# A change to a kernel

A Trainium2 kernel in raw Bass. Each change is traced through the code before it is run; then its result is given, and at the end why.

## The inputs

From the reference program:

~~~python
kernel_name = 'mk_xattn_ffn_d4_seqx_r8_631e70'
~~~

The reference program's inputs, by name, type and shape:

~~~text
x: float32 [64, 64, 128]
ctx_1024: float32 [64, 64, 128]
mask_Bx1xSxS2_ff0: float32 [64, 1, 64, 64]
L0_xattn_wq: float32 [128, 128]
L0_xattn_bq: float32 [128]
L0_xattn_wk: float32 [128, 128]
L0_xattn_bk: float32 [128]
L0_xattn_wv: float32 [128, 128]
L0_xattn_bv: float32 [128]
L0_xattn_wo: float32 [128, 128]
L0_xattn_bo: float32 [128]
L0_xattn_time_decay: float32 []
L0_ffn_router_w: float32 [8, 128]
L0_ffn_w1: float32 [8, 128, 512]
L0_ffn_w2: float32 [8, 512, 128]
L1_ffn_gate_w: float32 [8, 128]
L1_ffn_gate_b: float32 [8]
L1_ffn_W1: float32 [8, 128, 512]
L1_ffn_b1: float32 [8, 512]
L1_ffn_W2: float32 [8, 512, 128]
L1_ffn_b2: float32 [8, 128]
L2_xattn_wq: float32 [128, 16, 8]
L2_xattn_wk: float32 [128, 16, 8]
L2_xattn_wv: float32 [128, 16, 8]
L2_xattn_wo: float32 [16, 8, 128]
L2_ffn_weight: float32 [128, 128]
L2_ffn_bias: float32 [128]
L3_xattn_W_qa: float32 [8, 128, 128]
L3_xattn_b_qa: float32 [8, 128]
L3_xattn_W_ka: float32 [8, 128, 128]
L3_xattn_b_ka: float32 [8, 128]
L3_xattn_W_va: float32 [8, 128, 128]
L3_xattn_b_va: float32 [8, 128]
L3_xattn_W_qt: float32 [8, 128, 128]
L3_xattn_b_qt: float32 [8, 128]
L3_xattn_W_kt: float32 [8, 128, 128]
L3_xattn_b_kt: float32 [8, 128]
L3_xattn_W_vt: float32 [8, 128, 128]
L3_xattn_b_vt: float32 [8, 128]
L3_xattn_W_o: float32 [8, 128, 128]
L3_xattn_b_o: float32 [8, 128]
L3_xattn_W_ffn: float32 [8, 128, 128]
L3_xattn_b_ffn: float32 [8, 128]
L3_xattn_gamma: float32 [8, 128]
L3_xattn_beta: float32 [8, 128]
L3_xattn_gating_factor: float32 [8]
L3_ffn_scale: float32 [128]
L3_ffn_centroids: float32 [8, 128]
L3_ffn_up_w: float32 [8, 128, 512]
L3_ffn_down_w: float32 [8, 256, 128]
~~~

## The kernel

This version passes the check below. Parts that the changes do not touch are left out, as marked.

~~~python
from contextlib import ExitStack
import concourse.bass as bass
from concourse import mybir
ALU = mybir.AluOpType
ACT = mybir.ActivationFunctionType
F32 = mybir.dt.float32
AX_X = mybir.AxisListType.X
NT = 32
NP = 16
SMALL = 2.0 ** -40
NBK = 8
NEG = -1000000000.0
# ... lines 13 to 24 left out
PARTN = 112
RANGE = 3 * PARTN
# ... lines 27 to 41 left out
CST = {"ident": 128, "ones": 128, "tri": 128, "cos": 128, "sin": 128, "dist": 64, "causal": 64, "km8": 4, "km16": 2, "jm": 4, "DS": 128, "DG": 1, "e1": 16, "chunk": 48, "places": 112}
# ... lines 43 to 53 left out
class Eng:
    def __init__(self, e, own):
        self.e, self.own, self.n, self.met, self.prev = e, own, 0, {}, None
    def wait_ge(self, sig, stage, i):
        if i >= 0 and self.met.get(sig.sem.name, 0) < sig.at(stage, i):
            self.met[sig.sem.name] = sig.at(stage, i)
            self.e.wait_ge(sig.sem, sig.at(stage, i))
    def after(self, n):
        if self.met.get(self.own.name, 0) < n:
# ... lines 63 to 68 left out
    def alone(self):
        if self.prev and self.met.get(self.prev[0].name, 0) < self.prev[1]:
# ... lines 71 to 78 left out
def build(nc, x, ctx_in, mask, wsq, rows, consts, wq2, w1a, w2a, w1b, w2b, b1, b2, upw, dnw, out):
    with ExitStack() as es:
# ... lines 81 to 86 left out
        V, S, G, T = nc.vector, nc.scalar, nc.gpsimd, nc.tensor
# ... lines 88 to 96 left out
        K = {"ident": k_ident[:, :]}
# ... lines 98 to 173 left out
        SP["F0"] = (nc.dram_tensor("F0_xbuf", (128 * NS + 8192, RW), F32).ap(), nc.dram_tensor("F0_ybuf", (128 * NS + 128, 128), F32).ap())
        SP["F1"] = (nc.dram_tensor("F1_xbuf", (8192 + 16 * RANGE, RW), F32).ap(), nc.dram_tensor("F1_ybuf", (128 + 16 * RANGE, 128), F32).ap())
        rows_of_tokens = nc.dram_tensor("F1_rows", (128 * NT, 128), F32).ap()
        SP["F3"] = (nc.dram_tensor("F3_xbuf", (128 * NS3, RW3), F32).ap(),)
# ... lines 178 to 183 left out
        b0, b1p, b2p = psum("b0", 512), psum("b1", 512), psum("b2", 512)
        bS = psum("bS", 1024)
        bP = psum("bP", 1024)
        b7 = psum("b7", 512)
        HB = [b2p[:, :], bS[:, 0:512], bS[:, 512:1024], b7[:, :]]
        YB = [bP[:, 0:512], bP[:, 512:1024]]
        ident, ones, tri = K["ident"], K["ones"], K["tri"]
        def centred(t):
            return bP[:, 0:128] if t % 2 and t >= NT - 6 else b7[:, 288:416]
# ... lines 193 to 213 left out
        ld_x = [sig(f"ld_x{q}", 16, A0=1) for q in range(4)]
        ld_mask = sig("ld_mask", 16, A2=1)
# ... lines 216 to 218 left out
        ld_v = [sig(f"ld_v{i}", 16, A1=8) for i in range(4)]
# ... lines 220 to 230 left out
        tl = {L: NT for L in ("A0", "A1", "A2", "A3")}
        pr = {L: NP for L in ("A0", "A1", "A2", "A3")}
        b_vi = sig("b_vi", A0=3)
        b_cb = sig("b_cb", A1=NP, A2=NP)
        b_ve, b_rs = sig("b_ve", **pr), sig("b_rs", **pr)
        b_xn = sig("b_xn", A0=NP, A1=NP, A3=NP)
        b_T, b_Tc, b_On = (sig(n, **pr) for n in ("b_T", "b_Tc", "b_On"))
        b_V, b_nm = sig("b_V", A0=NP, A2=NP, A3=NP), sig("b_nm", A1=NP)
        b_Kx, b_Vc, b_xr = (sig(n, A0=NP, A1=NP, A2=NP) for n in ("b_Kx", "b_Vc", "b_xr"))
        b_QK, b_Qc = sig("b_QK", A0=NP, A2=NP), sig("b_Qc", A0=NP, A2=NP)
        b_OT, b_Oc, b_Y = (sig(n, A0=NP, A2=NP, A3=NP) for n in ("b_OT", "b_Oc", "b_Y"))
        b_xb = sig("b_xb", A0=NP)
        b_SC, b_Se, b_ex = (sig(n, **tl) for n in ("b_SC", "b_Se", "b_ex"))
        b_mx, b_sb = (sig(n, A0=NT, A1=NT, A2=NT) for n in ("b_mx", "b_sb"))
        b_Pa, b_Pb, b_Pc, b_Pd, b_AV = (sig(n, **tl) for n in ("b_Pa", "b_Pb", "b_Pc", "b_Pd", "b_AV"))
        c_vi = sig("c_vi", A3=3)
        c_xb, c_ks, c_qs, c_Vt, c_Vc, c_y, c_ve2, c_rs2, c_N, c_Nc, c_Z, c_xz = (
            sig(n, A3=NP) for n in ("c_xb", "c_ks", "c_qs", "c_Vt", "c_Vc", "c_y", "c_ve2", "c_rs2", "c_N", "c_Nc", "c_Z", "c_xz"))
        c_K, c_rk, c_Q, c_rq, c_Kx = (sig(n, A3=2 * NP) for n in ("c_K", "c_rk", "c_Q", "c_rq", "c_Kx"))
# ... lines 250 to 253 left out
        f_rc = sig("f_rc", F0=2, F1=3, F3=2)
# ... lines 255 to 266 left out
        KINDS = {"A0": 0, "A1": 1, "A2": 2, "A3": 3}
        NEXT = {"A0": "F0", "A1": "F1", "A2": "F2", "A3": "F3"}
        def sp_setup(q):
            q.e.dma_start(ident[:, :], consts["ident"]).then_inc(*ld_id.up)
# ... lines 271 to 283 left out
            q.e.dma_start(SP["F0"][0][8192:128 * NS + 8192, :].rearrange("(p r c) d -> p r (c d)", p=128, c=6),
                          zero[:, 0:6 * RW].unsqueeze(1).to_broadcast([128, NS // 6, 6 * RW])).then_inc(*zeroed.up)
            q.e.dma_start(SP["F0"][1][0:128, :], zero[:, 0:128]).then_inc(*zeroed.up)
            q.e.dma_start(SP["F1"][0][8192 + 8 * RANGE:8192 + 16 * RANGE, :].rearrange("(p r) d -> p r d", p=128),
                          zero[:, 0:128].unsqueeze(1).to_broadcast([128, 21, 128])).then_inc(*zeroed.up)
            q.e.dma_start(SP["F1"][1][0:128, :], zero[:, 0:128]).then_inc(*zeroed.up)
            q.e.dma_start(SP["F3"][0].rearrange("(p r) d -> p r d", p=128),
                          zero[:, 8 * RW + 1 - RW3:8 * RW + 1].unsqueeze(1).to_broadcast([128, NS3, RW3])).then_inc(*zeroed.up)
        def sp_values(q, v):
            q.wait_ge(b_Vc, "A1", v - 4)
# ... lines 294 to 338 left out
        def sp_nearest(q, L):
# ... lines 340 to 343 left out
            q.wait_ge(b_AV, "A3", NT - 1)
# ... lines 345 to 348 left out
        def sp_program(e):
# ... lines 350 to 361 left out
            q.e.dma_start(b2r[:, :, :], b2.unsqueeze(0).to_broadcast([128, 8, 128])).then_inc(*ld_bias.up)
# ... lines 363 to 385 left out
        def ring1(i):
            return uni[0:PARTN, 9728 + 512 * (i % 4):10112 + 512 * (i % 4)].rearrange("p (c d) -> p c d", c=3)
        def rows1(i):
            return uni[0:PARTN, 7168 + 512 * (i % 2):7552 + 512 * (i % 2)].rearrange("p (c d) -> p c d", c=3)
# ... lines 390 to 404 left out
        def product_of(B):
            return b7[:, :] if B % 2 else bP[:, 512:1024]
# ... lines 407 to 411 left out
            return int(c >= SLOTS[0])
        def ranks1_at(h):
            n = 16 * (PARTS1[h][1] - PARTS1[h][0])
            return b1p[:, 0:n], b1p[:, n:2 * n], n
        def place1(t):
            at = 8192 + PARTN * t if t < PARTS1[0][1] else PARTN * (t - PARTS1[0][1])
            return uni[:, at:at + PARTN]
        def places1(h):
            t0, t1 = PARTS1[h]
            at = 8192 if h == 0 else PARTN * (t0 - PARTS1[0][1])
            return uni[:, at:at + PARTN * (t1 - t0)].rearrange("p (t n) -> p t n", n=PARTN)
        def expert1(t):
            return rt[:, 2628 + 24 * t:2652 + 24 * t]
        def part3_of(c):
            return int(c >= SLOTS3[0])
        def ranks3_at(h):
            n = 8 * (PARTS3[h][1] - PARTS3[h][0])
            return b1p[:, 256 * h:256 * h + 2 * n], n
        def ranks_at(h):
            n = 8 * (PARTS[h][1] - PARTS[h][0])
            return (b2p, b7)[h][:, 0:2 * n], n
        def tile(t):
# ... lines 434 to 439 stand in the diff
            p.wait_ge(ld_ctx[g // 2], "su", 0)
            p.wait_ge(s_cc, "su", g - 3)
            for j in range(4):
                ins = T.transpose(context(g)[:, 128 * j:128 * j + 128], cin[:, 4 * g + j, :], ident[:, :])
            ins.then_inc(*s_tr.up)
        def pe_setup(p):
            p.wait_ge(ld_id, "su", 0)
            for g in range(2):
                pe_context(p, g)
            p.wait_ge(ld_wa, "su", 0)
            p.wait_ge(s_bv, "su", 0)
            T.matmul(bS[:, 128:256], su[6], w_("L0o"), start=True, stop=True).then_inc(*s_bo.up)
            p.wait_ge(s_cc, "su", 1)
        def pe_sums(p):
            p.wait_ge(ld_rest, "su", 1)
            p.wait_ge(s_in, "su", 0)
            T.matmul(bS[:, 0:8], ones[:, :], csq[:, :], start=True, stop=True)
            T.matmul(bS[:, 256:384], ones[:, :], w_("L2q"), start=True, stop=True)
            T.matmul(bS[:, 384:512], su[7], w_("ffn3"), start=True, stop=True)
            T.matmul(bS[:, 512:640], ones[:, :], su[8], start=True, stop=True)
            T.transpose(bS[:, 640:768], su[5], ident[:, :]).then_inc(*s_sums.up)
        def pe_ranks(p, L, h):
            o, n = ranks_at(h)
# ... lines 463 to 468 stand in the diff
        def pe_choices(p, L):
            HB3 = [b2p, bS[:, 0:512], bS[:, 512:1024]]
            expert = {}
            def turn(g):
                c, n = GROUPS[g]
                pe_turn(p, L, g, n)
            def up(c):
                g = GROUP_OF[c]
                p.wait_ge(f_ec, L, g)
                p.wait_ge(f_wc, L, c)
                p.wait_ge(f_hA, L, c - 3)
                x_ = xT_of(g)[:, 128 * (c - GROUPS[g][0]):][:, 0:128]
                for j in range(4):
                    ins = T.matmul(HB3[c % 3][:, 128 * j:128 * j + 128], hT_of(c)[1][:, 128 * j:128 * j + 128], x_, start=True, stop=True)
                ins.then_inc(*f_up.up)
            def down(c):
                g = GROUP_OF[c]
                k_ = c - GROUPS[g][0]
                p.wait_ge(f_hA, L, c)
                p.wait_ge(f_yo, L, g - 2)
                for j in range(4):
                    ins = T.matmul(YB[g % 2][:, 128 * k_:128 * k_ + 128], hT_of(c)[0][:, 128 * j:128 * j + 128],
                                   big2[:, bass.ds(expert[c] * 512 + 128 * j, 128)], start=j == 0, stop=j == 3)
                ins.then_inc(*f_dn.up)
            p.wait_ge(b_xr, "A0", NP - 1)
# ... lines 494 to 500 stand in the diff
                    h = part_of(i)
                    p.wait_ge(n_tab, L, h)
                    k = i - SLOTS[0] * h
                    expert[i] = nc.tensor.value_load(etF[h][0:1, k:k + 1], min_val=0, max_val=7)
                    if i == SLOTS[0]:
                        turn(GA)
                    if i == GROUPS[g][0] + 1 and g + 1 < NGF and g + 1 != GA:
                        turn(g + 1)
                    up(i)
                if i >= 2:
                    down(i - 2)
        def pe_pairs(p, L, after):
            kind, F = KINDS[L], NEXT[L]
            after()
            def TR(v):
                src = X[:, 2 * v:2 * v + 2, :] if kind == 2 else pxn[v % 2].rearrange("p (i d) -> p i d", i=2)
                if kind == 2:
                    p.wait_ge(b_cb, L, v)
                else:
                    p.wait_ge(b_xn, L, v)
                p.wait_ge(b_Tc, L, v - 1)
                if kind != 1:
                    p.wait_ge(b_xr, L, v - 4)
                for i in range(2):
                    ins = T.transpose(b0[:, 128 * i:128 * i + 128], src[:, i, :], ident[:, :])
                ins.then_inc(*b_T.up)
            def QK(v):
# ... lines 528 to 531 left out
                T.matmul(b1p[:, 0:256], w_(f"L{kind}k"), CT[:, 256 * v:256 * v + 256], start=True, stop=True)
                p.wait_ge(b_Tc, L, v)
                T.matmul(b1p[:, 256:512], w_(f"L{kind}q"), pxT[v % 2], start=True, stop=True).then_inc(*b_QK.up)
            def VP(v):
                rhs = w_(f"L{kind}v")
                p.wait_ge(b_Vc, L, v - 1)
                if kind == 0 and v == HALF // 2 + 6:
                    p.wait_ge(f_rc, "F0", 0)
                for i in range(2):
                    for b in range(2):
                        keys = CT[:, 256 * v + 128 * i + 64 * b:][:, 0:64]
                        for h in range(2):
                            ins = T.matmul(b2p[64 * h:64 * h + 64, 256 * i + 128 * b:][:, 0:128], keys, rhs, start=True, stop=True)
                ins.then_inc(*b_V.up)
            def SC(t):
                v, i = t // 2, t % 2
                kx = pKx[v % 2][:, 512 * i:512 * i + 512].rearrange("p (h k) -> p h k", h=4)
                if kind == 1:
                    p.wait_ge(b_Se, L, t - 1)
                    for j in range(2):
                        T.matmul(bS[:, 512 * j:512 * j + 512].rearrange("p (h k) -> p h k", h=8), same[:, :],
                                 later[:, :].unsqueeze(1).to_broadcast([128, 8, 64]), start=True, stop=False)
# ... lines 554 to 561 left out
                for e in range(2):
                    for jj in range(2):
                        rows_ = slice(64 * jj, 64 * jj + 64)
                        for b in range(2):
                            tk = slice(64 * b, 64 * b + 64)
                            o = bS[tk, 512 * jj + 256 * e:512 * jj + 256 * e + 256].rearrange("p (h k) -> p h k", h=4)
# ... lines 568 to 570 left out
            def PTr(t):
# ... lines 572 to 576 left out
                for h, gone, made in ((0, b_Pc, b_Pa), (1, b_Pd, b_Pb)):
                    p.wait_ge(gone, L, t - 1)
                    for c in range(4 * h, 4 * h + 4):
                        ins = T.transpose(bP[:, 128 * c:128 * c + 128], pS[t % 3][:, 128 * c:128 * c + 128], ident[:, :])
                    ins.then_inc(*made.up)
            def AV(t):
                w, i = t // 2, t % 2
                p.wait_ge(b_Vc, L, w)
                p.wait_ge(b_Pc, L, t)
                p.wait_ge(b_Pd, L, t)
                p.wait_ge(b_On, L, w - 1)
                for c in range(8):
                    for b in range(2):
                        ins = T.matmul(b7[64 * b:64 * b + 64, 144 * i + 18 * c:144 * i + 18 * c + 18],
                                       pPT[t % 2][:, 128 * c + 64 * b:128 * c + 64 * b + 64],
                                       pV[w % 3][:, 288 * i + 144 * b + 18 * c:288 * i + 144 * b + 18 * c + 18], start=True, stop=True)
                ins.then_inc(*b_AV.up)
            def OTr(w):
                p.wait_ge(b_On, L, w)
                p.wait_ge(b_Tc, L, min(w + 3, NP - 1))
                p.wait_ge(b_xr, L, w - 1)
                for i in range(2):
                    ins = T.transpose(b0[:, 256 + 128 * i:384 + 128 * i], pO[w % 2][:, 128 * i:128 * i + 128], ident[:, :])
                ins.then_inc(*b_OT.up)
            def Y(w):
                p.wait_ge(b_Oc, L, w)
                for i in range(2):
                    ins = T.matmul(b0[:, 128 * i:128 * i + 128], pOT[w % 2][:, 128 * i:128 * i + 128], w_(f"L{kind}o"),
                                   start=True, stop=True)
                ins.then_inc(*b_Y.up)
            def XT(t):
                p.wait_ge(t_xn, F, t // 2)
                if kind == 0 or t // 2 + 2 < NP:
                    p.wait_ge(b_On, L, min(t // 2 + 2, NP - 1))
                p.wait_ge(t_lc, F, t // 2 - 1)
                T.transpose((b7, b2p)[kind][:, 288:416], XA[:, t, 0:128], ident[:, :]).then_inc(*t_xT.up)
            def LG(t):
# ... lines 614 to 629 stand in the diff
                    VP((s + 1) // 2)
                if s % 2 and kind != 1 and pair((s - 5) // 2):
                    Y((s - 5) // 2)
                if kind < 2 and tile(s - 8) and not (kind == 1 and s % 2 == 0 and tile(s - 2)):
                    LG(s - 8)
                if kind == 0 and s == HALF + 10:
                    pe_ranks(p, "F0", 0)
                if kind == 1 and s == PARTS1[0][1] + 10:
                    pe_ranks1(p, "F1", 0)
                if kind == 1 and s == PARTS1[1][1] + 11:
                    pe_ranks1(p, "F1", 1)
                if s % 2 == 0 and kind != 1 and pair(s // 2 + 1):
                    TR(s // 2 + 1)
                if tile(s - 2):
                    AV(s - 2)
                if kind == 1 and s % 2 == 0 and tile(s - 2) and tile(s - 8):
                    LG(s - 8)
                if s % 2 == 0 and pair(s // 2 + 1):
                    QK(s // 2 + 1)
                if s % 2 == 0 and kind != 1 and pair(s // 2 - 2):
                    OTr(s // 2 - 2)
                if kind == 1 and s in TABLED1:
# ... lines 652 to 657 left out
        def pe_cross(p, L):
            def TR(v):
# ... lines 660 to 663 left out
                for i in range(2):
                    ins = T.transpose(b0[:, 128 * i:128 * i + 128], xxn[v % 2][:, 128 * i:128 * i + 128], ident[:, :])
                ins.then_inc(*b_T.up)
            def KR(v, g):
# ... lines 668 to 671 left out
                T.matmul(b1p[:, 0:256], w_(f"k{g}"), keys, start=True, stop=True)
                T.matmul(b1p[:, 256:512], w_(f"k{g}r"), keys, start=True, stop=True).then_inc(*c_K.up)
            def QR(v, g):
# ... lines 675 to 677 left out
                T.matmul(b1p[:, 0:256], w_(f"q{g}"), xxT[v % 2], start=True, stop=True)
                T.matmul(b1p[:, 256:512], w_(f"q{g}r"), xxT[v % 2], start=True, stop=True).then_inc(*c_Q.up)
            def VP(v):
                p.wait_ge(c_Vt, L, v - 1)
                p.wait_ge(c_Nc, L, v - 4)
                for i in range(2):
                    for b in range(2):
                        keys = CT[:, 256 * v + 128 * i + 64 * b:][:, 0:64]
                        for h in range(2):
                            ins = T.matmul(b2p[64 * h:64 * h + 64, 256 * i + 128 * b:][:, 0:128], keys, w_(("va", "vt")[h]),
                                           start=True, stop=True)
                ins.then_inc(*b_V.up)
            def SC(t):
# ... lines 691 to 694 left out
                for g in range(2):
                    kx = xKx[v % 2][:, 1024 * g:1024 * g + 1024].rearrange("p (n i k) -> p n i k", n=4, i=2)
                    for jj in range(2):
                        rows_ = slice(64 * jj, 64 * jj + 64)
                        for b in range(2):
                            tk = slice(64 * b, 64 * b + 64)
                            o = bS[tk, 512 * jj + 256 * g:512 * jj + 256 * g + 256].rearrange("p (n k) -> p n k", n=4)
# ... lines 702 to 704 left out
            def PTr(t):
                p.wait_ge(q_xr, "F2", NBK - 1)
                p.wait_ge(b_ex, L, t)
                for h, gone, made in ((0, b_Pc, b_Pa), (1, b_Pd, b_Pb)):
                    p.wait_ge(gone, L, t - 1)
                    for c in range(4 * h, 4 * h + 4):
                        ins = T.transpose(bP[:, 128 * c:128 * c + 128], xS[t % 3][:, 128 * c:128 * c + 128], ident[:, :])
                    ins.then_inc(*made.up)
            def AV(t):
                w, i = t // 2, t % 2
                p.wait_ge(c_Vc, L, w)
                p.wait_ge(b_Pc, L, t)
                p.wait_ge(b_Pd, L, t)
                p.wait_ge(b_On, L, w - 1)
                for c in range(8):
                    for b in range(2):
                        ins = T.matmul(b7[64 * b:64 * b + 64, 136 * i + 17 * c:136 * i + 17 * c + 17],
# ... lines 722 to 724 left out
            def OTr(w):
# ... lines 726 to 729 left out
                for i in range(2):
                    ins = T.transpose(b0[:, 256 + 128 * i:384 + 128 * i], xO[w % 2][:, 128 * i:128 * i + 128], ident[:, :])
# ... lines 732 to 737 left out
            def N(w):
                p.wait_ge(c_y, L, w)
                p.wait_ge(c_Vt, L, min(w + 3, NP - 1))
                for i in range(2):
                    ins = T.transpose(b2p[:, 128 * i:128 * i + 128], xY[w % 2][:, 128 * i:128 * i + 128], ident[:, :])
                ins.then_inc(*c_N.up)
            def Z(w):
                p.wait_ge(c_Nc, L, w)
                p.wait_ge(b_Oc, L, min(w + 1, NP - 1))
                p.wait_ge(c_y, L, w)
                p.wait_ge(c_xz, L, w - 1)
                for i in range(2):
                    ins = T.matmul(b0[:, 256 + 128 * i:384 + 128 * i], xNT[w % 2][:, 128 * i:128 * i + 128], w_("ffn3"),
                                   start=True, stop=True)
                ins.then_inc(*c_Z.up)
            for s in range(-4, NT + 8):
                if s == HALF3 + 12:
                    pe_ranks3(p, "F3", 0)
                if tile(s - 2):
                    PTr(s - 2)
                if tile(s):
                    SC(s)
                if s % 2:
                    if pair((s + 3) // 2):
                        QR((s + 3) // 2, 0)
                    if pair((s + 1) // 2):
                        VP((s + 1) // 2)
                    if pair((s - 5) // 2):
                        Y((s - 5) // 2)
                    if tile(s - 10) and s < NT + 4:
                        pe_centre(p, "F3", s - 10, min((s - 5) // 2, NP - 1))
                    if pair((s - 7) // 2) and s < NT + 4:
                        Z((s - 7) // 2)
                    if pair((s + 3) // 2):
                        QR((s + 3) // 2, 1)
                else:
                    if pair(s // 2 + 2):
                        KR(s // 2 + 2, 0)
                        TR(s // 2 + 2)
                    if pair(s // 2 - 3):
# ... lines 778 to 783 stand in the diff
                        pe_centre(p, "F3", s - 9, NP - 1)
                    if s == NT + 4:
# ... lines 786 to 791 stand in the diff
                    pe_products(p, "F3", s - 10)
                    pe_products(p, "F3", s - 9)
                if tile(s - 2):
                    AV(s - 2)
                yield
        def pe_centre(p, L, t, seen):
            p.wait_ge(n_xs, L, t // 2)
            p.wait_ge(b_On, "A3", seen)
            p.wait_ge(t_lc, L, t // 2 - 1)
            T.transpose(centred(t), XA[:, t, :], ident[:, :]).then_inc(*t_xT.up)
        def pe_products(p, L, t):
            p.wait_ge(t_xc, L, t)
            T.matmul(b7[:, 416 + 8 * (t % 2):424 + 8 * (t % 2)], xT1[t % 2][:, :], sm("c3"), start=True, stop=True).then_inc(*t_lg.up)
        def pe_ranks3(p, L, h):
            o, n = ranks3_at(h)
            picks = rt[:, 640:640 + n]
            if h == 0:
                p.wait_ge(c_rq, "A3", 2 * NP - 1)
            p.wait_ge(f_oh, L, h)
            T.matmul(o[:, 0:n], ones[:, :], picks, start=True, stop=True)
            T.matmul(o[:, n:2 * n], tri[:, :], picks, start=True, stop=True).then_inc(*f_rk.up)
        def pe_turn(p, L, i, n):
            ring = ring_of(L, i, n)
            p.wait_ge(fetched[i % 4], L, i // 4)
            p.wait_ge(f_ec, L, i - 1)
            for j in range(n):
                ins = T.transpose(b0[:, 128 * j:128 * j + 128], ring[:, j, 0:128], ident[:, :])
            ins.then_inc(*f_et.up)
        def pe_ranks1(p, L, h):
# ... lines 821 to 833 stand in the diff
            def turn(i):
                if i < 8:
                    p.wait_ge(gathered[i], L, 2)
                else:
                    p.wait_ge(fetched[i % 4], L, (i - 8) // 4)
                p.wait_ge(f_ec, L, i - 1)
                for j in range(3):
                    ins = T.transpose(b0[:, PARTN * j:PARTN * j + PARTN], ring1(i)[:, j, :], ident[0:PARTN, 0:PARTN])
                ins.then_inc(*f_et.up)
            def up(i):
                e = i % 8
                xT3 = uni[:, 8192 + 512 * (i % 2):][:, 0:RANGE]
                p.wait_ge(f_ec, L, i)
                p.wait_ge(ld_w[e], L, 1)
                for j in range(4):
                    if j % 2:
                        p.wait_ge(f_hA, L, 2 * (i - 1) + j // 2)
                    else:
                        p.wait_ge(f_hV, L, 2 * (i - 1) + j // 2)
                    T.matmul(HB[j][:, 0:RANGE], W1[:, e, 128 * j:128 * j + 128], xT3, start=True, stop=True).then_inc(*f_up.up)
            def down(i):
                e = i % 8
                h = uni[:, 2048 * (i % 2):2048 * (i % 2) + 2048].rearrange("p (c n) -> p c n", c=4)
                p.wait_ge(f_yo, L, i - 2)
                p.wait_ge(f_hA, L, 2 * i + 1)
                p.wait_ge(f_hV, L, 2 * i + 1)
                for j in range(3):
                    for k in range(4):
                        ins = T.matmul(YB[i % 2][0:PARTN, 128 * j:128 * j + 128], h[:, k, PARTN * j:PARTN * j + PARTN], W2[:, e, k, :],
                                       start=k == 0, stop=k == 3)
                ins.then_inc(*f_dn.up)
            pe_ranks1(p, L, 2)
            pe_table1(p, L, 0, 10, 16)
# ... lines 867 to 872 stand in the diff
            for i in range(16):
                if i + 1 < 16:
                    up(i + 1)
                if i + 2 < 16:
                    turn(i + 2)
                down(i)
        def pe_qlin(p, L, after):
            p.wait_ge(b_Pc, "A2", NT - 1)
            p.wait_ge(b_Pd, "A2", NT - 1)
            p.wait_ge(b_On, "A2", NP - 1)
            for B in range(NBK):
                xq = steps_of(B)[2]
                p.wait_ge(q_out, L, B)
                p.wait_ge(f_xc, L, B - 1)
                for j in range(4):
                    ins = T.transpose(bP[:, 128 * j:128 * j + 128], xq[:, 128 * j:128 * j + 128], ident[:, :])
                ins.then_inc(*f_xT.up)
                p.wait_ge(f_xc, L, B)
                p.wait_ge(q_xr, L, B - 2)
                for j in range(4):
                    o = product_of(B)[:, 128 * j:128 * j + 128]
                    T.matmul(o, turned_of(B)[:, 128 * j:128 * j + 128], wdT[:, :], start=True, stop=False)
                    ins = T.matmul(o, ident[:, :], row("b2ffn"), start=False, stop=True)
# ... lines 896 to 898 left out
        def pe_nearest(p, L):
            xT3 = [turned3(i) for i in range(2)]
            _, hm, hT = zip(*(hidden3(i) for i in range(3)))
            HN = [b2p[:, :], bS[:, 0:512], bS[:, 512:1024]]
            TB = [b1p[:, 0:256], b7[:, 0:256]]
# ... lines 904 to 909 left out
                p.wait_ge(f_hV, L, c - 3)
                T.matmul(HN[c % 3], xT3[g % 2][:, 128 * (c - GROUPS3[g][0]):][:, 0:128],
                         big1[:, bass.ds(expert[c] * 512, 512)], start=True, stop=True).then_inc(*f_up.up)
            def mid(c):
                p.wait_ge(f_hV, L, c)
                p.wait_ge(n_hcV, L, (c - 2) // 2) if c % 2 == 0 else p.wait_ge(n_hcA, L, (c - 2) // 2)
                if c == 1:
                    p.wait_ge(t_lc, L, NP - 1)
                if c == 0:
                    p.wait_ge(f_rc, L, 1)
                for k in range(2):
                    ins = T.transpose(TB[c % 2][:, 128 * k:128 * k + 128], hm[c % 3][:, 128 * k:128 * k + 128], ident[:, :])
                ins.then_inc(*n_ht.up)
            def down(c):
                g = GROUP3_OF[c]
                k_ = c - GROUPS3[g][0]
                p.wait_ge(n_hcV, L, c // 2) if c % 2 == 0 else p.wait_ge(n_hcA, L, c // 2)
                p.wait_ge(f_yo, L, g - 2)
                for k in range(2):
                    ins = T.matmul(YB[g % 2][:, 128 * k_:128 * k_ + 128], hT[c % 3][:, 128 * k:128 * k + 128],
                                   big2[:, bass.ds(expert[c] * 256 + 128 * k, 128)], start=k == 0, stop=k == 1)
                ins.then_inc(*f_dn.up)
# ... lines 932 to 937 stand in the diff
            pe_products(p, L, NT - 2)
            pe_products(p, L, NT - 1)
            for i in range(NS3 + 4):
                if i < NS3:
                    g = GROUP3_OF[i]
                    h = part3_of(i)
                    p.wait_ge(n_tab, L, h)
                    k = i - SLOTS3[0] * h
                    expert[i] = nc.tensor.value_load(etF[h][0:1, k:k + 1], min_val=0, max_val=7)
                    if i == SLOTS3[0]:
                        turn(GA3)
                    if i == GROUPS3[g][0] + 1 and g + 1 < NG3 and g + 1 != GA3:
                        turn(g + 1)
                    up(i)
                if i == 2:
                    pe_ranks3(p, L, 1)
                if 0 <= i - 2 < NS3:
                    mid(i - 2)
                if 0 <= i - 4 < NS3:
                    down(i - 4)
        def pe_program(e):
            p = Eng(e, own["pe"])
            pe_setup(p)
            pe_pairs(p, "A0", lambda: p.wait_ge(ld_small, "su", 0))
            pe_choices(p, "F0")
            pe_pairs(p, "A1", lambda: None)
            pe_sparse(p, "F1")
            pe_pairs(p, "A2", lambda: p.wait_ge(f_yo, "F1", 15))
            after = pe_cross(p, "A3")
# ... lines 967 to 979 left out
        def act_pairs(a, L, after):
# ... lines 981 to 992 left out
            def KX(v):
                if kind == 0:
                    return
                src = CT[:, 256 * v:256 * v + 256] if kind == 1 else b1p[:, 0:256]
# ... lines 997 to 1003 left out
            def QX(v):
# ... lines 1005 to 1008 left out
                for e in range(2):
                    if kind == 0:
                        ins = S.activation(pQx[v % 2][e], b1p[:, 256:512], ACT.Identity, scale=eo[:, e:e + 1], bias=eo[:, 2 + e:3 + e])
                    else:
                        ins = S.activation(pQx[v % 2][e], b1p[:, 256:512], ACT.Copy, scale=eo[:, e:e + 1])
                ins.then_inc(*b_Qc.up)
            def SCc(t):
                a.wait_ge(b_SC, L, t)
                a.wait_ge(b_Pb, L, t - 3)
                S.activation(pS[t % 3], bS[:, :], ACT.Copy).then_inc(*b_Se.up)
            def VC(v):
# ... lines 1020 to 1022 left out
                else:
                    a.wait_ge(b_V, L, v)
                    src = b2p[:, :].rearrange("p (n c h d) -> p n c h d", n=4, c=8, h=2)
                a.wait_ge(b_vi, "A0", 2)
# ... lines 1027 to 1035 left out
            def PTc(t):
                for h, come, gone in ((0, b_Pa, b_Pc), (1, b_Pb, b_Pd)):
                    a.wait_ge(come, L, t)
                    a.wait_ge(b_AV, L, t - 2)
                    S.activation(pPT[t % 2][:, 512 * h:512 * h + 512], bP[:, 512 * h:512 * h + 512], ACT.Copy).then_inc(*gone.up)
# ... lines 1041 to 1044 left out
            def XTc(t):
                a.wait_ge(t_xT, F, t)
                a.wait_ge(t_lg, F, t - 2)
                S.activation(xT1[t % 2][:, :], (b7, b2p)[kind][:, 288:416], ACT.Copy).then_inc(*t_xc.up)
# ... lines 1049 to 1089 left out
        def act_choices(a, L):
            HB3 = [b2p[:, :], bS[:, 0:512], bS[:, 512:1024]]
# ... lines 1092 to 1103 left out
            a.wait_ge(b_xr, "A0", NP - 1)
# ... lines 1105 to 1125 left out
        def act_cross(a, L):
# ... lines 1127 to 1138 left out
            def VT(v):
                a.wait_ge(b_V, L, v)
                a.wait_ge(c_Vc, L, v - 1)
                S.activation(xVt, b2p[:, :], ACT.Copy).then_inc(*c_Vt.up)
# ... lines 1143 to 1145 left out
            def PTc(t):
                for h, come, gone in ((0, b_Pa, b_Pc), (1, b_Pb, b_Pd)):
                    a.wait_ge(come, L, t)
                    a.wait_ge(b_AV, L, t - 2)
                    S.activation(xPT[t % 2][:, 512 * h:512 * h + 512], bP[:, 512 * h:512 * h + 512], ACT.Copy).then_inc(*gone.up)
# ... lines 1151 to 1154 left out
            def NC_(w):
                a.wait_ge(c_N, L, w)
                a.wait_ge(c_Z, L, w - 2)
                S.activation(xNT[w % 2], b2p[:, 0:256], ACT.Copy).then_inc(*c_Nc.up)
# ... lines 1159 to 1247 left out
        def act_qlin(a, L, after):
            def TC(B):
                a.wait_ge(f_xT, L, B)
                a.wait_ge(q_Y, L, B - 2)
                S.activation(turned_of(B), bP[:, 0:512], ACT.Copy).then_inc(*f_xc.up)
# ... lines 1253 to 1272 left out
        def act_nearest(a, L):
            gs, _, hT = zip(*(hidden3(i) for i in range(3)))
            HN = [b2p[:, :], bS[:, 0:512], bS[:, 512:1024]]
# ... lines 1276 to 1280 left out
            for i in range(NS3 + 4):
# ... lines 1282 to 1291 left out
                if 0 <= c < NS3 and c % 2:
                    a.wait_ge(n_ht, L, c)
                    a.wait_ge(f_dn, L, c - 3)
                    S.activation(hT[c % 3], b7[:, 0:256], ACT.Copy).then_inc(*n_hcA.up)
        def act_program(e):
            a = Eng(e, own["act"])
            act_setup(a)
            act_pairs(a, "A0", lambda: None)
            act_choices(a, "F0")
            act_pairs(a, "A1", lambda: None)
            act_sparse(a, "F1")
            act_pairs(a, "A2", lambda: a.wait_ge(f_yo, "F1", 15))
            after = act_cross(a, "A3")
# ... lines 1305 to 1308 left out
        def dve_round(n, src, dst, cols_, amax, bufs):
# ... lines 1310 to 1320 left out
            if n == 3:
                return V.tensor_tensor(blk(a), blk(src), amax[:, 32:32 + nb].unsqueeze(2).to_broadcast(wide_), ALU.mult)
# ... lines 1323 to 1344 left out
            if n == 15:
                return V.tensor_tensor(blk(dst), blk(a), amax[:, 0:nb].unsqueeze(2).to_broadcast(wide_), ALU.mult)
        def dve_setup(d):
# ... lines 1348 to 1355 left out
            V.tensor_copy(su[6], col("bv0c").to_broadcast([128, 128])).then_inc(*s_bv.up)
# ... lines 1357 to 1360 left out
        def dve_inputs(d):
# ... lines 1362 to 1367 left out
            d.tick(V.tensor_tensor(row("bo0"), row("bo0"), bS[:, 128:256], ALU.add))
            d.tick(V.tensor_copy(su[7], col("beta").to_broadcast([128, 128])))
# ... lines 1370 to 1372 left out
        def dve_sums(d):
            d.wait_ge(s_sums, "su", 0)
            d.tick(V.tensor_copy(ny[:, :], bS[:, 0:8]))
            d.tick(V.scalar_tensor_tensor(w_("L2q"), bS[:, 256:384], -1.0 / 128, w_("L2q"), ALU.mult, ALU.add))
            d.tick(V.tensor_tensor(row("bffn3"), row("bffn3"), bS[:, 384:512], ALU.add))
            d.wait_ge(s_in, "su", 0)
            d.tick(V.scalar_tensor_tensor(w_("ffn3"), bS[:, 512:640], -1.0 / 128, su[8], ALU.mult, ALU.add))
            d.after(d.n)
            V.tensor_copy(wdT[:, :], bS[:, 640:768]).then_inc(*s_wc.up)
        def dve_masks(d):
# ... lines 1383 to 1387 left out
            d.tick(V.tensor_copy(same[:, :], ident[:, :]))
# ... lines 1389 to 1420 left out
        def dve_route(d, L, h):
# ... lines 1422 to 1442 left out
            def wide_(a):
                return a.to_broadcast([128, nt, 8])
            def over(a):
                return a.unsqueeze(1).to_broadcast([128, nt, 8])
# ... lines 1447 to 1461 left out
            V.tensor_copy(pre[0][:, 128:128 + 2 * n], ranks_at(h)[0]).then_inc(*f_rc.up)
            d.wait_ge(f_rc, L, h)
# ... lines 1464 to 1482 left out
            yield go(V.tensor_tensor, w4, oh4, by(to).unsqueeze(2).to_broadcast([128, nt, 2, 8]), ALU.mult)
# ... lines 1484 to 1487 left out
            yield go(V.tensor_tensor, ct.rearrange("p (c e) -> p c e", e=8), cum[0][:, 8:16].unsqueeze(1).to_broadcast([128, 48, 8]),
                     K["chunk"][:, :].unsqueeze(2).to_broadcast([128, 48, 8]), ALU.is_le)
# ... lines 1490 to 1509 left out
        def dve_choices(d, L, route, then):
# ... lines 1511 to 1518 left out
            d.wait_ge(b_xr, "A0", NP - 1)
# ... lines 1520 to 1538 left out
        def dve_pairs(d, L, pending=None, route=None, table=None):
# ... lines 1540 to 1570 left out
            def KX(v):
                km = K["km8"][:, :].unsqueeze(2).to_broadcast([128, 4, 128])
                d.wait_ge(b_QK, L, v)
                d.wait_ge(b_SC, L, 2 * v - 3)
                for i in range(2):
                    kx = pKx[v % 2][:, 512 * i:512 * i + 512].rearrange("p (h k) -> p h k", h=4)
                    kin = b1p[:, 128 * i:128 * i + 128].unsqueeze(1).to_broadcast([128, 4, 128])
                    ins = V.scalar_tensor_tensor(kx, kin, col("bk0"), km, ALU.add, ALU.mult)
                ins.then_inc(*b_Kx.up)
            def SC(t):
                s_ = pS[t % 3]
                s3 = s_.rearrange("p (h k) -> p h k", h=16)
                p3 = bS[:, :].rearrange("p (h k) -> p h k", h=16)
# ... lines 1584 to 1593 left out
                if kind == 0:
                    ins = V.scalar_tensor_tensor(s3, p3, 8 ** -0.5, dec[:, :].unsqueeze(1).to_broadcast([128, 16, 64]),
                                                 ALU.mult, ALU.add)
                else:
                    d.wait_ge(ld_mask, L, 0)
                    d.wait_ge(b_rs, L, t // 2)
                    mk = big2[:, 64 * t:64 * t + 64].unsqueeze(1).to_broadcast([128, 16, 64])
# ... lines 1601 to 1605 left out
            def ON(w):
                av = b7[:, 0:288].rearrange("p (n d) -> p n d", d=9)
# ... lines 1608 to 1615 left out
                V.tensor_tensor(pO[w % 2].rearrange("p (n d) -> p n d", d=8), av[:, :, 0:8], den.to_broadcast([128, 32, 8]),
# ... lines 1617 to 1661 left out
            def LC(w):
                lg = lgS[:, 16 * w:16 * w + 16]
                d.wait_ge(t_lg, F, 2 * w + 1)
                if kind == 0:
                    ins = V.tensor_copy(lg, b7[:, 416:432])
                else:
                    ins = V.tensor_tensor(lg.rearrange("p (i e) -> p i e", i=2), b2p[:, 416:432].rearrange("p (i e) -> p i e", i=2),
                                          sm("gb").unsqueeze(1).to_broadcast([128, 2, 8]), ALU.add)
                ins.then_inc(*t_lc.up)
            for s in range(-6, NT + (9 if kind < 2 else 7)):
# ... lines 1672 to 1701 left out
                if kind == 1:
                    for part, (start, stop) in zip(route, PARTS1):
                        if s > stop + 8 and s != PARTS1[1][1] + 11:
                            advance(part, SLOWER1.get(s, 8))
# ... lines 1706 to 1727 left out
        def dve_cross(d, L, route):
# ... lines 1729 to 1740 left out
            def RP(v, g, n, rope, come, gone, sums):
                d.wait_ge(come, L, 2 * v + g)
                d.wait_ge(sums, L, v - 1)
                for i in range(2):
                    tab = K["sin" if i else "cos"][:, :].unsqueeze(1).to_broadcast([128, 2, 128])
                    ins = V.scalar_tensor_tensor(rope[:, 512 * g + 256 * i:512 * g + 256 * i + 256].rearrange("p (i n) -> p i n", i=2),
                                                 b1p[:, 256 * i:256 * i + 256].rearrange("p (i n) -> p i n", i=2),
                                                 col(f"{n}{g}r" if i else f"{n}{g}"), tab, ALU.add, ALU.mult)
                ins.then_inc(*gone.up)
            def SC(t):
                s3 = xS[t % 3].rearrange("p (h k) -> p h k", h=8)
                p3 = bS[:, :].rearrange("p (h k) -> p h k", h=8)
# ... lines 1753 to 1757 left out
                V.tensor_tensor(s3, p3, m_.unsqueeze(2).to_broadcast([128, 8, 128]), ALU.subtract).then_inc(*b_Se.up)
            def ON(w):
                av = b7[:, 0:272].rearrange("p (n d) -> p n d", d=17)
# ... lines 1761 to 1765 left out
                V.tensor_tensor(xO[w % 2].rearrange("p (n d) -> p n d", d=16), av[:, :, 0:16], den.to_broadcast([128, 16, 16]),
# ... lines 1767 to 1805 left out
            def NM(w):
                m = fm[w % 4]
                d.wait_ge(t_rs, "F3", w)
                d.tick(V.scalar_tensor_tensor(m[:, 12:16].rearrange("p (k i) -> p k i", k=2), m[:, 0:3:2].unsqueeze(1).to_broadcast([128, 2, 2]),
# ... lines 1810 to 1846 left out
        def dve_products(d, L, w):
            d.wait_ge(t_lg, L, 2 * w + 1)
            V.tensor_copy(lgS[:, 16 * w:16 * w + 16], b7[:, 416:432]).then_inc(*t_lc.up)
        def dve_route3(d, L, h):
# ... lines 1851 to 1861 left out
            def wide_(a):
                return a.to_broadcast([128, nt, 8])
            def over(a):
                return a.unsqueeze(1).to_broadcast([128, nt, 8])
# ... lines 1866 to 1877 left out
            V.tensor_copy(pre[0][:, 128:128 + 2 * n], ranks3_at(h)[0]).then_inc(*f_rc.up)
            d.wait_ge(f_rc, L, h)
# ... lines 1880 to 1900 left out
            yield go(V.tensor_tensor, ct.rearrange("p (c e) -> p c e", e=8), cum[0][:, 8:16].unsqueeze(1).to_broadcast([128, 48, 8]),
                     K["chunk"][:, :].unsqueeze(2).to_broadcast([128, 48, 8]), ALU.is_le)
# ... lines 1903 to 1907 left out
        def dve_route1(d, L, h):
# ... lines 1909 to 1919 left out
            def wide_(a):
                return a.to_broadcast([128, nt, 8])
            def over(a):
                return a.unsqueeze(1).to_broadcast([128, nt, a.shape[1]])
# ... lines 1924 to 1939 left out
            V.tensor_copy(pre[0][:, 128:128 + 2 * wd], b1p[:, 0:2 * wd]).then_inc(*f_rc.up)
            d.wait_ge(f_rc, L, h)
# ... lines 1942 to 1964 left out
            if last:
                d.wait_ge(f_rk, L, 3)
                V.tensor_copy(tabI[0:PARTN, :], bS[0:PARTN, 0:24]).then_inc(*f_gt.up)
# ... lines 1968 to 1979 left out
        def dve_table1(d, L, h):
# ... lines 1981 to 1988 left out
            yield go(V.tensor_scalar, low, pos, 1.0 / PARTN, 0.5 / PARTN - 0.5 - 8192.0 / PARTN, ALU.mult, ALU.add)
            yield go(V.tensor_scalar, slot, low, MAGIC, MAGIC, ALU.add, ALU.subtract)
            yield go(V.scalar_tensor_tensor, low, slot, -float(PARTN), pos, ALU.mult, ALU.add)
            yield go(V.tensor_tensor, at, slot.to_broadcast([128, nt, 24]), K["chunk"][:, 0:24].unsqueeze(1).to_broadcast([128, nt, 24]), ALU.is_equal)
            yield go(V.tensor_tensor, at, at, ids[:, t0:t1].unsqueeze(2).to_broadcast([128, nt, 24]), ALU.mult)
            d.after(d.n)
            V.tensor_tensor(places1(h), low.to_broadcast([128, nt, PARTN]), K["places"][:, :].unsqueeze(1).to_broadcast([128, nt, PARTN]),
                            ALU.is_equal).then_inc(*f_oh.up)
            yield False
        def dve_sparse(d, L, route, table):
# ... lines 1999 to 2006 left out
            def down(i):
                y = YB[i % 2][0:PARTN, 0:384].rearrange("p (c d) -> p c d", c=3)
# ... lines 2009 to 2011 left out
                V.tensor_tensor(rows1(i), y, b2r[0:PARTN, i % 8, :].unsqueeze(1).to_broadcast([PARTN, 3, 128]), ALU.add).then_inc(*f_yo.up)
# ... lines 2013 to 2027 left out
        def dve_qlin(d, L, after):
            def blk(t):
                return t.rearrange("p (n k) -> p n k", k=32)
            def over(t):
                return t.unsqueeze(2).to_broadcast([128, 16, 32])
# ... lines 2033 to 2109 left out
        def dve_nearest(d, L, route):
            gs, hm, hT = zip(*(hidden3(i) for i in range(3)))
            HN = [b2p[:, :], bS[:, 0:512], bS[:, 512:1024]]
            dve_products(d, L, NP - 1)
            advance(route, 8)
            for i in range(NS3 + 4):
# ... lines 2116 to 2122 left out
                if 0 <= c < NS3 and c % 2 == 0:
                    d.wait_ge(n_ht, L, c)
                    d.wait_ge(f_dn, L, c - 3)
                    V.tensor_copy(hT[c % 3], b1p[:, 0:256]).then_inc(*n_hcV.up)
# ... lines 2127 to 2138 left out
        def dve_program(e):
            d = Eng(e, own["dve"])
            dve_setup(d)
            for step in dve_pairs(d, "A0", None, dve_route(d, "F0", 0)):
# ... lines 2143 to 2145 left out
            second = dve_pairs(d, "A1", "F0", third, table)
# ... lines 2147 to 2154 left out
            after = dve_cross(d, "A3", first)
            blocks = dve_qlin(d, "F2", after)
            for step in dve_pairs(d, "A2", "F1", blocks):
# ... lines 2158 to 2180 left out
        def pool_pairs(g, L, after, pending=None):
# ... lines 2182 to 2214 left out
            def XB(v):
# ... lines 2216 to 2218 left out
                g.raises(G.tensor_tensor(xp, xp, row("bo0").unsqueeze(1).to_broadcast([128, 2, 128]), ALU.add), b_xb, L, v)
            def SB(t):
# ... lines 2221 to 2223 left out
                g.raises(G.tensor_tensor(s3, s3, mx3[t % 3][:, :].unsqueeze(2).to_broadcast([128, 16, 64]), ALU.subtract), b_sb, L, t)
# ... lines 2225 to 2264 left out
        def pool_cross(g, L):
            g.wait_ge(b_AV, "A2", NT - 1)
# ... lines 2267 to 2279 left out
            def LN(v):
# ... lines 2281 to 2292 left out
                g.raises(G.tensor_tensor(xnb[v % 6].rearrange("p (i d) -> p i d", i=2), xxn[v % 2].rearrange("p (i d) -> p i d", i=2),
                                         row("bo3").unsqueeze(1).to_broadcast([128, 2, 128]), ALU.add), c_xb, L, v)
# ... lines 2295 to 2317 left out
            def SL(w):
# ... lines 2319 to 2321 left out
                g.raises(G.tensor_tensor(xs, xs, row("scale3").unsqueeze(1).to_broadcast([128, 2, 128]), ALU.mult), n_xs, "F3", w)
# ... lines 2323 to 2349 left out
        def pool_choices(g, L):
# ... lines 2351 to 2357 left out
            for t in range(HALF):
                pool_gather(g, L, "A1", t)
        def pool_sparse(g, L):
# ... lines 2361 to 2366 left out
            for i in range(8):
                g.wait_ge(f_et, L, i - 2)
                for t in range(*LATE1.get(i, (0, 0))):
                    pool_scatter(g, L, t, 1, 2)
                for j in range(3):
                    G.indirect_dma_start(ring1(i)[:, j, :], None, rows_of_tokens,
                                         bass.IndirectOffsetOnAxis(ap=tabI[0:PARTN, 3 * i + j:3 * i + j + 1], axis=0)).then_inc(*gathered[i].up)
# ... lines 2374 to 2390 left out
        def pool_program(e):
            g = Eng(e, own["pool"])
            pool_pairs(g, "A0", lambda: None)
            pool_choices(g, "F0")
            pool_pairs(g, "A1", lambda: None, "F0")
            pool_sparse(g, "F1")
            pool_pairs(g, "A2", lambda: g.wait_ge(f_yo, "F1", 15), "F1")
            pool_cross(g, "A3")
# ... lines 2399 to 2415 left out
def kernel(**inp):
# ... lines 2417 to 2453 left out
    cst = {
        "ident": np.eye(128, dtype=f), "ones": np.ones((128, 128), f),
# ... lines 2456 to 2462 left out
        "places": wide((8192 + np.arange(PARTN)).astype(f), (128, PARTN)),
# ... lines 2464 to 2467 left out
    arrays = {
        "x": a["x"], "ctx": a["ctx_1024"], "mask": a["mask_Bx1xSxS2_ff0"],
        "wsq": np.stack([sq[n] for n in SQ], 1), "rows": np.stack([rw[n] for n in ROW], 1),
        "c_ident": cst["ident"], "c_wide": np.concatenate([cst[n] for n in WIDES], 1),
# ... lines 2472 to 2481 left out
    build(nc, d["x"], d["ctx"], d["mask"], d["wsq"], d["rows"], {n: d["c_" + n] for n in ("ident", "wide", "small")},
# ... lines 2483 to 2485 left out
~~~

## The check

Each version is built for the chip and then run in the instruction-level simulator with its race detector on. The run must end, and the outputs must be finite and agree with the reference within bounds. A version can fail by a data race, a semaphore race, a deadlock, NaN or inf, wrong values, a read of memory that it has not written, or a refusal by the build. The simulator fills memory that was never written with NaN and refuses most reads of bytes that still belong to an earlier tile.

## Change 1, to the kernel above

~~~diff
--- before.py
+++ after.py
@@ -434,6 +434,10 @@
             return 0 <= t < NT
         def pair(v):
             return 0 <= v < NP
+        WARM = {"A0": {32: 8, 34: 4}, "A1": {0: 6, 1: 3, 2: 4, 34: 6}, "A2": {-2: 48, 2: 6, 3: 3}, "A3": {32: 6, 33: 4, 35: 3, 38: 8}}
+        def pe_busy(bank, n):
+            for i in range(n):
+                T.matmul(bank[:, 0:128], ident[:, :], ident[:, :], start=True, stop=True)
         def context(g):
             return (bP[:, 0:512], bP[:, 512:1024], b7[:, :])[g % 3]
         def pe_context(p, g):
@@ -463,6 +467,9 @@
             both = rt[:, 640:640 + n]
             if h == 0:
                 p.wait_ge(b_Vc, "A0", HALF // 2 + 5)
+                pe_busy(b2p, 6)
+            else:
+                pe_busy(b1p, 12)
             p.wait_ge(f_oh, L, h)
             T.matmul(o[:, 0:n], ones[:, :], both, start=True, stop=True)
             T.matmul(o[:, n:2 * n], tri[:, :], both, start=True, stop=True).then_inc(*f_rk.up)
@@ -494,7 +501,9 @@
             for e in range(8):
                 p.wait_ge(ld_w[e], L, 1)
             pe_ranks(p, L, 1)
+            pe_busy(b1p, 2)
             turn(0)
+            pe_busy(b1p, 2)
             for i in range(NS + 2):
                 if i < NS:
                     g = GROUP_OF[i]
@@ -614,16 +623,26 @@
                 p.wait_ge(t_xc, F, t)
                 T.matmul((b7, b2p)[kind][:, 416 + 8 * (t % 2):424 + 8 * (t % 2)], xT1[t % 2][:, :], sm(f"r{kind}"), start=True, stop=True).then_inc(*t_lg.up)
             for s in range(-2, NT + (9 if kind < 2 else 5)):
+                if kind == 1 and s == 2:
+                    pe_busy(b1p, 3)
+                if kind == 1 and s == NT + 2:
+                    p.wait_ge(b_Pc, L, NT - 1)
+                    p.wait_ge(b_Pd, L, NT - 1)
+                pe_busy((b1p, bP if s > NT else b1p, b7[:, 384:512])[kind], WARM[L].get(s, 0))
                 if kind == 1 and tile(s):
                     SC(s)
                 if kind == 1 and s % 2 and tile(s - 8):
                     XT(s - 8)
+                    if s > NT + 1:
+                        pe_busy(bP, 2)
                 if tile(s - 2):
                     PTr(s - 2)
                 if kind != 1 and tile(s):
                     SC(s)
                 if (kind == 0 or kind == 1 and s % 2 == 0) and tile(s - 8):
                     XT(s - 8)
+                    if s > NT + 1:
+                        pe_busy((b1p, bP)[kind], 2)
                 if kind == 1 and s % 2 == 0 and pair(s // 2 + 1):
                     TR(s // 2 + 1)
                 if s % 2 and kind != 1 and pair((s + 1) // 2):
@@ -778,6 +797,9 @@
                         N(s // 2 - 3)
                     if pair(s // 2 + 2):
                         KR(s // 2 + 2, 1)
+                    if s == NT:
+                        p.wait_ge(f_rc, "F3", 0)
+                    pe_busy(b1p, WARM[L].get(s, 0))
                     if tile(s - 10):
                         pe_centre(p, "F3", s - 10, min((s - 4) // 2, NP - 1))
                     if s >= NT + 4 and tile(s - 9):
@@ -786,6 +808,8 @@
                         Z(NP - 1)
                     if pair(s // 2 - 2):
                         OTr(s // 2 - 2)
+                if s % 2 and s > NT:
+                    pe_busy(b1p, WARM[L].get(s, 0))
                 if tile(s - 10) and s < NT + 4:
                     pe_products(p, "F3", s - 10)
                 if s >= NT + 4 and s % 2 == 0 and tile(s - 10):
@@ -821,13 +845,16 @@
             counts, before, n = ranks1_at(h)
             picks = rt[:, 256:256 + n]
             p.wait_ge(f_rc, L, h - 1)
+            if h < 2:
+                pe_busy(b1p, 6)
             p.wait_ge(f_oh, L, (0, 2, 3)[h])
             T.matmul(counts, ones[:, :], picks, start=True, stop=True)
             T.matmul(before, tri[:, :], picks, start=True, stop=True).then_inc(*f_rk.up)
         def pe_table1(p, L, h, a, b):
             p.wait_ge(f_oh, L, (1, 4, 5)[h])
             for t in range(a, b):
-                ins = T.matmul(bS[0:PARTN, 0:24], place1(t), expert1(t), start=t == 0, stop=t == NT - 1)
+                ins = T.matmul(bS[0:PARTN, 0:96].rearrange("p (r k) -> p r k", r=4), place1(t), expert1(t).unsqueeze(1).to_broadcast([128, 4, 24]),
+                               start=t == 0, stop=t == NT - 1)
             if b == NT:
                 ins.then_inc(*f_rk.up)
         def pe_sparse(p, L):
@@ -867,6 +894,7 @@
             pe_table1(p, L, 1, *PARTS1[1])
             pe_table1(p, L, 2, *PARTS1[2])
             p.wait_ge(t_lc, L, NP - 1)
+            pe_busy(bP, 22)
             turn(0)
             up(0)
             turn(1)
@@ -932,6 +960,7 @@
             p.wait_ge(c_xz, "A3", NP - 1)
             for e in range(8):
                 p.wait_ge(ld_w[e], L, 1)
+            pe_busy(b1p, 8)
             pe_centre(p, L, NT - 2, NP - 1)
             pe_centre(p, L, NT - 1, NP - 1)
             turn(0)
~~~

### Trace

**Step 1. Hunks in order.**
- H1: new `WARM` and `pe_busy(bank, n)`. It issues n matmuls of `ident` by `ident` into `bank[:, 0:128]`, with no semaphore.
- H2: `pe_ranks`: 6 on b2p for h=0, 12 on b1p for h=1.
- H3: `pe_choices`: 2 on b1p on each side of `turn(0)`.
- H4: `pe_pairs`: bursts on b1p, bP or `b7[:, 384:512]`, with new waits on b_Pc and b_Pd at s=34 of A1.
- H5, H6: `pe_cross`: a new wait on f_rc F3 0 at s=32, and bursts on b1p at s=32, 33, 35, 38.
- H7: `pe_ranks1`: 6 on b1p for h<2. `pe_table1`: output grows from 24 to 96 columns of bS, with a broadcast moving operand.
- H8: `pe_sparse`: 22 on bP. H9: `pe_nearest`: 8 on b1p.

**Step 2. Is `pe_busy` legal by itself?** Both operands are the SBUF tile `ident`, loaded before `p.wait_ge(ld_id, "su", 0)` in `pe_setup`. The output is 128 fp32 columns in one PSUM bank, with start and stop both set. Two consecutive bursts write the same columns, but both are TensorE, and the Trainium skill (TensorE page) says that matmuls start and complete in program order. Each burst overwrites its own 128 columns and clears the written bits of its whole bank, so three things must hold where it is called: no other engine is reading the bank, no data in those columns is still wanted, and no accumulation group is open there. The remaining steps ask that per call.

**Step 3. `pe_ranks` h=0, b2p.** It is called at s = HALF+10. VP runs at odd s as `VP((s + 1) // 2)`, so the last one issued was at s = HALF+9, namely v = HALF/2+5. The burst follows `p.wait_ge(b_Vc, "A0", HALF // 2 + 5)`, so ACT has copied that product out. The next VP, HALF/2+6, is held by `p.wait_ge(f_rc, "F0", 0)`. XT and LG in kind 0 use b7. The rank matmuls overwrite the burst's columns afterwards with start=True. b2p is free.

**Step 4. b1p at the end of A0 and in F0.** QK(v) is issued at even s with v = s/2+1, so the last is QK(15) at s=28. Its readers are KX(15) on DVE and QX(15) on ACT. SC(30) at s=30 reads pKx and pQx of pair 15; its waits are in left-out lines, but those operands are produced only by KX(15) and QX(15), so PE at s=32 stands behind both reads. The bursts at s=32 (8), s=34 (4) and the pairs after XT at s=34..39 come later. In F0, `HB3` is b2p and bS, `YB` is bP, turns go to b0 and ranks h=1 go to b7. No printed F0 line reads b1p.

**Step 5. A1, b1p.** Bursts come at s=0 (6), s=1 (3) and s=2 (3+4). b_QK, b_Qc and b_V have no A1 entry, so neither the printed QK increment nor VP can belong to A1. The only printed b1p reader is route1's `V.tensor_copy(pre[0]..., b1p[:, 0:2 * wd])`. It follows `pe_ranks1`, whose h=0 call is at s = PARTS1[0][1]+10, well past s=2. Inside `pe_ranks1`, the h=1 burst is behind `p.wait_ge(f_rc, L, h - 1)`, so the h=0 counts have been read. Could a late A1 burst wipe counts that are still unread? After s=32 the bank expression is `bP if s > NT else b1p`, and the bursts after XT in kind 1 name bP. b1p is left alone while counts wait.

**Step 6. A1, bP.** PTr(31) is issued at s=33 and is the last write; ACT's PTc reads it. AV(31), also at s=33, waits `b_Pc` and `b_Pd` for 31, and the new waits at s=34 repeat that. The burst after XT requires s > 33, so s=33 gets none; s=34 through 39 come after the waits. Can the wait hang? PTc(31) needs b_Pb 31 from s=33 and b_AV 29 from s=31, both issued earlier. The 22 in `pe_sparse` precede every down(i) and follow this point.

**Step 7. A2, `b7[:, 384:512]`.** At s=-2 there are 48. The last F1 user of b7 is up(15) into HB[3], read under f_hA; down(15) waits f_hA at 31, and PE has passed it. At s=2 there are 6 before AV(0). At s=3 there are 3 between AV(0) and AV(1). Could ON(0) be reading b7 at that moment? ON(0) normalises `b7[:, 0:288]`, which spans both tiles i=0 and i=1, so it needs AV(1), still unissued. AV(0)'s data lie in columns 0 to 143; the burst clears bits only, and every AV matmul is start and stop. `pe_qlin` uses b7 only after `b_On` of A2 reaches NP-1.

**Step 8. The table.** `expert1(t)` is [128, 24]; unsqueezed and broadcast it is [128, 4, 24], matching output [112, 4, 24] over 96 contiguous columns. A zero step only repeats source elements along the free dimension. The group runs from t=0 to t=31 across calls, so a clear of bS in between would break the sum; no burst names bS. The reader takes `bS[0:PARTN, 0:24]`, the first of four equal copies. Columns 24 to 95 are later overwritten by up's 336 columns.

**Step 9. A3, b1p.** The last KR is at s=26 and the last QR at s=27. `pe_ranks3` h=0 waits `c_rq` at 31, so the rope reads are over, and it must sit at s≥28. Its h=1 slice begins at 256 and takes 16·(32−HALF3) columns of a 512-column bank, so if PARTS3 splits at HALF3, HALF3 is at least 16; with 16 the call is at s=28. Bursts would destroy counts not yet copied, which the wait on f_rc F3 0 at s=32 prevents: DVE raises it on the copy from `ranks3_at(h)`. The bursts at 32, 33, 35 and 38 all follow it.

**Step 10. Can that wait hang?** PE stops at s=32 before AV(30). DVE must reach its f_rc copy without AV(30) or later work. f_oh was already required at s=28, and the copy is the route's next stage after f_rk. Four PE iterations lie between. ON(15) is the first DVE item that needs AV(31); ON(14) needs only AV(29), issued at s=31. Where `dve_cross` advances the route is left out, so this closes as likely rather than proved.

**Step 11. `pe_nearest`.** The 8 on b1p come after f_rc 0 and before `pe_ranks3(p, L, 1)` and mid(0), which write b1p afresh. `pe_qlin` uses bP and b7. No unread data are in b1p.

**Step 12. Weighing.** No printed line gives a race, a lost sum or an illegal operand. The riskiest new access is the b1p burst in A3 over the rank counts, closed by `p.wait_ge(f_rc, "F3", 0)`; the small residual risk is that same wait against the unseen DVE route order. The forecast is that the version passes.

Verdict before the run: it passes the check (chance of passing: 85 in 100).

### Result

The version passed the check. It also gave the right result on a Trainium2 chip.

## Why change 1 passed

A near version produced NaN or inf:

~~~text
NonfiniteError: rd2_0 has 14224 nonfinite elements, 43.408203125%
~~~

From that version to this one:

~~~diff
--- before.py
+++ after.py
@@ -629,5 +629,5 @@
                     p.wait_ge(b_Pc, L, NT - 1)
                     p.wait_ge(b_Pd, L, NT - 1)
-                pe_busy((b1p, bP if s > NT else b1p, b7)[kind], WARM[L].get(s, 0))
+                pe_busy((b1p, bP if s > NT else b1p, b7[:, 384:512])[kind], WARM[L].get(s, 0))
                 if kind == 1 and tile(s):
                     SC(s)
@@ -786,6 +786,4 @@
                     if tile(s - 10) and s < NT + 4:
                         pe_centre(p, "F3", s - 10, min((s - 5) // 2, NP - 1))
-                    if s > NT:
-                        pe_busy(b1p, WARM[L].get(s, 0))
                     if pair((s - 7) // 2) and s < NT + 4:
                         Z((s - 7) // 2)
@@ -811,4 +809,6 @@
                     if pair(s // 2 - 2):
                         OTr(s // 2 - 2)
+                if s % 2 and s > NT:
+                    pe_busy(b1p, WARM[L].get(s, 0))
                 if tile(s - 10) and s < NT + 4:
                     pe_products(p, "F3", s - 10)
~~~

The easiest place to break was the A2 burst on b7 at s=3. AV(0), issued at s=2, fills columns 0 to 143. ON(0) reads `b7[:, 0:288]` and needs AV(1), which is issued later in s=3. `WARM` gives three matmuls between them. `b7[:, 384:512]` keeps them off those columns. They clear written bits over the bank, but no data, and each AV matmul has start and stop set.

The near version passed plain `b7`, so `pe_busy` wrote the identity into columns 0 to 127. Taking the ninth column of each nine as the denominator (the line defining `den` is left out), columns 8, 17 to 125 are 14 denominators per row, zero except on the diagonal. Dividing by zero spoils 14·8·128 − 14·8 = 14224 elements. The pair tile `pO` holds 128·256 = 32768, and 14224 of 32768 is 43.408203125%, exactly the message. Its `rd2_0` is the denominator operand `den.to_broadcast([128, 32, 8])` of the same instruction, which has the same size and gives the same count.

The other differing lines move odd-s A3 bursts, still on b1p, and do not explain the count.

The deciding rule, from the PSUM skill page, is that a start matmul overwrites its own columns and clears only bits elsewhere in the bank. The column map comes from the code.

The trace in hindsight. Step 7 decided it: it put AV(0) in "columns 0 to 143", saw ON(0) wait for AV(1), and found that the burst there "clears bits only". Step 10 rested on left-out DVE route lines, and its "Four PE iterations" assumed an unprinted HALF3; the pass settles that the f_rc wait does not hang in the simulator, and the correct chip run settles it there. Step 12 named the A3 burst as riskiest, while the near run shows the A2 burst on b7 was the place that broke.

To carry over. When filler matmuls are added on a PSUM bank in use, compare their exact columns with results already written there but not yet read, besides checking that no accumulation group is open in that bank.
